# A change to a kernel

A Trainium2 kernel in raw Bass. Each change is traced through the code before it is run; then its result is given, and at the end why.

## The inputs

From the reference program:

~~~python
kernel_name = 'mk_recurrent_d1_jaxref_r8_e8dd9a'
~~~

The reference program's inputs, by name, type and shape:

~~~text
L0_attn_x: float32 [2, 2048, 128]
L0_attn_time_decay: float32 [16, 1]
L0_attn_time_first: float32 [16, 1]
L0_attn_time_mix: float32 [1, 1, 128]
L0_attn_Wk: float32 [128, 128]
L0_attn_Wv: float32 [128, 128]
L0_attn_Wr: float32 [128, 128]
L0_attn_Wo: float32 [128, 128]
L0_ffn_Wg: float32 [128, 8]
L0_ffn_bg: float32 [8]
L0_ffn_W1: float32 [8, 128, 512]
L0_ffn_b1: float32 [8, 512]
L0_ffn_W2: float32 [8, 512, 128]
L0_ffn_b2: float32 [8, 128]
~~~

## The kernel

This version passes the check below. Parts that the changes do not touch are left out, as marked.

~~~python
from contextlib import ExitStack
import concourse.bass as bass
from concourse import mybir
F32 = mybir.dt.float32
BF16 = mybir.dt.bfloat16
F16 = mybir.dt.float16
I32 = mybir.dt.int32
ALU = mybir.AluOpType
ACT = mybir.ActivationFunctionType
AX = mybir.AxisListType
P = 128
BATCH, T = 2, 2048
TOK = BATCH * T
NT = TOK // P
BLK = 512
TPB = BLK // P
NB = TOK // BLK
NBB = NB // BATCH
HEADS = 16
HEAD = P // HEADS
E = 8
HID = 512
HC = HID // P
RING = 8
OUT_RING = 8
HELD = NT
SCATTER_LAG = 5
LAG = 2
DEEP = LAG + 1
W1_RING = 4
BATCHES = [(0, 1), (1, 2)] + [(n, n + 2) for n in range(2, NT, 2)]
BATCH_AT = {first: m for m, (first, end) in enumerate(BATCHES)}
BATCH_OF = [m for m, (first, end) in enumerate(BATCHES) for _ in range(first, end)]
SLOTS = NT + E - 1
TURNS = -(-SLOTS // RING)
NS = TURNS * RING
GROUP = 8
SPARE = NS * P
XLOADS = 8
STAT = 6
LN_EPS = 1e-5
K_EPS = 1e-16
K_CLAMP = 60.0
INV_AFTER = 2 * NBB
EARLY = 3 * NBB
LATE = BATCH * 3 * NBB - EARLY
EXP_AFTER = 9
WARM_UP = 46
TAYLOR = 9
SMALL_DECAY = 0.5
ROUND = 12582912.0
HALF_STEP = 127.0 / 256.0
BQ = E * HC
BK = 3 * BQ
class Steps:
    def __init__(self, eng, sem):
        self.eng, self.sem, self.n = eng, sem, 0
    def link(self, ins, meanwhile=None):
        ins.then_inc(self.sem, 1)
        self.n = self.n + 1
        if meanwhile:
            meanwhile()
        self.eng.wait_ge(self.sem, self.n)
class Picks:
    def __init__(self, eng, name, table, top):
        self.eng, self.name, self.table, self.top = eng, name, table, top
        self.regs, self.vals = [], []
    def fetch_for(self, n):
        if n % GROUP or n >= NS:
            return
        m = n // GROUP
        if m >= 2:
            for r in self.regs[m - 2]:
                self.eng.free_register(r)
        regs = [self.eng.alloc_register(f"{self.name}_{n + i}") for i in range(GROUP)]
        self.eng.load(regs, self.table[0:1, n:n + GROUP])
        self.regs.append(regs)
        self.vals += [self.eng.snap(r, donate=True, min_val=0, max_val=self.top) for r in regs]
    def of(self, n):
        return self.vals[n]
def mixture_kernel(nc, x, time_decay, time_first, time_mix, Wk, Wv, Wr, Wo, Wg, bg, W1, b1, W2, b2, out):
    ctx = ExitStack()
    with ctx:
        def sb(name, shape, dt=F32):
            return ctx.enter_context(nc.sbuf_tensor(name, shape, dt))
        def bank(name):
            return ctx.enter_context(nc.psum_tensor(name, [P, BLK], F32))
        def sem(name):
            return ctx.enter_context(nc.semaphore(name))
        xn_rows = nc.dram_tensor("xn_rows", [TOK, P], F32).ap()
        g_rows = nc.dram_tensor("g_rows", [TOK + SPARE, P], F32).ap()
# ... lines 92 to 96 left out
        kT = sb("kT", [P, TOK])
        vT = sb("vT", [P, TOK])
        rT = sb("rT", [P, TOK])
# ... lines 100 to 127 left out
        a = sb("a", [P, 1])
        ef = sb("ef", [P, 1])
        ident = sb("ident", [P, P])
        before_q = sb("before_q", [P, P], BF16)
# ... lines 132 to 134 left out
        sqrt_eps = sb("sqrt_eps", [P, 1])
        keep = sb("keep", [P, NB])
        stats = sb("stats", [P, NT, STAT])
        msum = sb("msum", [P, NT])
# ... lines 139 to 166 left out
        padrow = sb("padrow", [P, NS])
        iota_f = sb("iota_f", [P, P])
        iota_q = sb("iota_q", [P, P], F16)
        iota_sh = sb("iota_sh", [P, NT], F16)
        tokc = sb("tokc", [P, NT])
        tokc_h = sb("tokc_h", [P, NT, 2], F16)
        ohlo = sb("ohlo", [P, NT, P], F16)
        ohhi_hidif = sb("ohhi_hidif", [P, 2, NT, NT], F16)
        ohhi, is_hi = ohhi_hidif[:, 0, :, :], ohhi_hidif[:, 1, :, :]
        pad_f = sb("pad_f", [P, NS])
        gidx = sb("gidx", [P, NT], I32)
        sidx = sb("sidx", [P, NS], I32)
        lgT_f = lgT[:, :, :].rearrange("p b t -> p (b t)")
        ecmp, match, rcmp = (lgT_f[:, m * NS * E:m * NS * E + n * E].rearrange("p (n e) -> p n e", e=E)
                             for m, n in enumerate((NS, NS, NT)))
        esum = sb("esum", [P, NS])
        etab = sb("etab", [P, NS], I32)
        xg = [sb(f"xg{j}", [P, P]) for j in range(RING)]
        xgT = xn_sb
        w1e = [sb(f"w1e{j}", [P, HID])[:, :] for j in range(W1_RING)]
        gout = [sb(f"gout{j}", [P, P]) for j in range(OUT_RING)]
        z = sb("z", [P, 2, BLK + 1])
        zk, zkv = z[:, 0, :], z[:, 1, :]
        ohhi_f = ohhi_hidif[:, :, :, :].rearrange("p a n s -> p (a n s)").bitcast(F32)
        hidT = [ohhi_f[:, 0:HID], ohhi_f[:, HID:2 * HID], sb("hidT2", [P, HID])[:, :]]
        xnT_f = xnT[:, :, :].rearrange("p b t -> p (b t)")
        rw = [xnT_f[:, m * BLK:(m + 1) * BLK] for m in range(NB)]
        ohlo_f = ohlo[:, :, :].rearrange("p n s -> p (n s)").bitcast(F32)
        den, rden, num, signum = (ohlo_f[:, m * BLK:(m + 1) * BLK] for m in range(4))
        psX, psH0, psH1, psT0, psT1, psY, psS, psG = [bank(f"ps{i}") for i in range(8)]
        psT = [psT0, psT1]
        psH = [psH0, psH1, psT0]
        psK = [psY, psH0, psH1]
        psL = [psH0, psH1]
        psB = [psG, psS]
        psR, psW = psX, psY
        ld_x = [sem(f"ld_x{j}") for j in range(XLOADS)]
        ld_proj = sem("ld_proj")
        ld_small = sem("ld_small")
        ld_w1 = sem("ld_w1")
        ld_w2 = sem("ld_w2")
        ld_dec = sem("ld_dec")
        ld_bias = sem("ld_bias")
        bias_clear = sem("bias_clear")
        ones_ready = sem("ones_ready")
        consts = sem("consts")
        pool_step = sem("pool_step")
        dve_step = sem("dve_step")
        act_step = sem("act_step")
        bias_ready = sem("bias_ready")
        sel_ready = sem("sel_ready")
        dec_ready = sem("dec_ready")
# ... lines 219 to 248 left out
        kvr_ps = sem("kvr_ps")
        kvr_out = sem("kvr_out")
        gathered = [sem(f"gathered{j}") for j in range(RING)]
        scattered = [sem(f"scattered{j}") for j in range(OUT_RING)]
        xgT_ps = sem("xgT_ps")
        layer1_in = sem("layer1_in")
        w1e_in = [sem(f"w1e_in{m}") for m in range(W1_RING)]
        b1T_ps = sem("b1T_ps")
        b1T_ready = sem("b1T_ready")
        hid_ps = sem("hid_ps")
        hid_ready = sem("hid_ready")
        y_ps = sem("y_ps")
        g_ready = sem("g_ready")
        k_capped = sem("k_capped")
        kef_ready = sem("kef_ready")
        k_ready = sem("k_ready")
        rw_ready = sem("rw_ready")
        s_ps = sem("s_ps")
        g_loaded = [sem(f"g_loaded{c}") for c in range(NB)]
        gated = sem("gated")
        prod_ready = sem("prod_ready")
        out_dve = sem("out_dve")
        stored = sem("stored")
        NCONST = 17
        KVR = [(w, c) for b in range(BATCH) for w in range(3) for c in range(b * NBB, (b + 1) * NBB)]
        AFTER_KVR = {pair: m + 1 for m, pair in enumerate(KVR)}
        bank_of = lambda m: psK[m % 3] if m < EARLY else psS
        Y_BANK = [(psG, psY, psT1)[n % 3] for n in range(SLOTS)]
        Y_LAST = [max([m for m in range(n) if Y_BANK[m] is Y_BANK[n]], default=-1) for n in range(SLOTS)]
        S_BANK = [psS, psX] + [psH[n % DEEP] for n in range(SLOTS - DEEP, SLOTS)] + Y_BANK[SLOTS - DEEP:]
        x_v = x.rearrange("b (n p) d -> p (b n) d", p=P)
        out_v = out.rearrange("b (n p) d -> p (b n) d", p=P)
        xn_v = xn_rows.rearrange("(n p) d -> p n d", p=P)
        g_v = g_rows[0:TOK, :].rearrange("(n p) d -> p n d", p=P)
        HALF = HN = NT // 2
        block = ctx.enter_context(nc.Block())
        @block.sync
        def _(sp):
            for j in range(XLOADS):
                tiles = slice(j * NT // XLOADS, (j + 1) * NT // XLOADS)
                sp.dma_start(x_sb[:, tiles, :], x_v[:, tiles, :]).then_inc(ld_x[j], 16)
            for t, w in enumerate((Wk, Wv, Wr, Wo)):
                sp.dma_start(wnat[:, t, :], w).then_inc(ld_proj, 16)
            sp.wait_ge(bias_clear, 1)
            for j in range(TPB):
                sp.dma_start(bgp[j * 32:j * 32 + E, :], bg.rearrange("(e o) -> e o", o=1)).then_inc(ld_bg, 16)
            sp.dma_start(b1_nat[:, :], b1.rearrange("e (c h) -> (e c) h", h=P)).then_inc(ld_bias, 16)
            for j in range(3):
                sp.dma_start(b2_nat[j * BQ:j * BQ + E, :], b2).then_inc(ld_bias, 16)
            sp.wait_ge(ld_small, 16 * 2)
            sp.wait_ge(ld_proj, 16 * 4)
# ... lines 300 to 310 left out
            experts = Picks(sp, "sp_expert", etab, E - 1)
            for n in range(SLOTS):
                experts.fetch_for(n)
                if n >= W1_RING:
# ... lines 315 to 317 left out
            for j in range(OUT_RING):
                sp.wait_ge(scattered[j], 16 * len(range(j, SLOTS, OUT_RING)))
            sp.wait_ge(rw_ready, NB)
            for c in range(NB):
                tiles = slice(c * TPB, (c + 1) * TPB)
                sp.dma_start(g_sb[:, tiles, :], g_v[:, tiles, :]).then_inc(g_loaded[c], 16)
            for c in range(NB):
                sp.wait_ge(out_dve, c + 1)
                sp.dma_start(out_v[:, c * TPB:(c + 1) * TPB, :],
                             g_sb[:, c * TPB:(c + 1) * TPB, :]).then_inc(stored, 16)
            sp.wait_ge(stored, 16 * NB)
        @block.gpsimd
        def _(pool):
# ... lines 331 to 335 left out
            g.affine_select(out=ident[:, :], in_=ident[:, :], compare_op=ALU.not_equal, fill=1.0, base=0,
                            pattern=[[-1, P]], channel_multiplier=1).then_inc(consts, 1)
            g.memset(bgp[:, :], 0.0)
            g.memset(b2_nat[:, :], 0.0).then_inc(bias_clear, 1)
            step.link(g.memset(wgpad[:, :, :], 0.0))
            step.link(g.memset(before_q[:, :], 0.0))
            g.affine_select(out=before_q[:, :], in_=before_q[:, :], compare_op=ALU.is_gt, fill=-1.0 / P, base=0,
                            pattern=[[1, P]], channel_multiplier=-1).then_inc(consts, 1)
            g.memset(ones_q[:, :], 1.0 / P).then_inc(consts, 1)
            step.link(g.memset(keep[:, :], 1.0))
            g.memset(keep[:, :].rearrange("p (b k) -> p b k", b=BATCH)[:, :, 0], 0.0).then_inc(consts, 1)
            g.memset(all_on[:, :], 1.0).then_inc(consts, 1)
            g.memset(xnT[:, :, 0], 0.0).then_inc(consts, 1)
            for n in range(1, TAYLOR + 1):
                last = g.memset(minus_over_n[:, n - 1:n], -1.0 / n)
            last.then_inc(consts, 1)
            g.iota(first[:, :], pattern=[[-1, E]], base=E, channel_multiplier=0,
                   allow_small_or_imprecise_dtypes=True).then_inc(consts, 1)
            step.link(g.iota(iota_f[:, :], pattern=[[1, P]], base=0, channel_multiplier=0,
                             allow_small_or_imprecise_dtypes=True))
            g.tensor_scalar(iota_q[:, :], iota_f[:, :], -1.0 / P, None, ALU.mult).then_inc(consts, 1)
            step.link(g.iota(iota_s[:, :], pattern=[[1, NS]], base=0, channel_multiplier=0,
                             allow_small_or_imprecise_dtypes=True))
            g.tensor_copy(iota_sh[:, :], iota_s[:, 0:NT]).then_inc(consts, 1)
            g.iota(turn[:, :, :], pattern=[[1, NS], [-1, E - 1]], base=0, channel_multiplier=0,
                   allow_small_or_imprecise_dtypes=True).then_inc(consts, 1)
            g.iota(ranks_e[:, :], pattern=[[-1, E]], base=E - 1, channel_multiplier=0,
                   allow_small_or_imprecise_dtypes=True).then_inc(consts, 1)
            step.link(g.iota(row_at[:, :], pattern=[[P, NT]], base=0, channel_multiplier=1,
                             allow_small_or_imprecise_dtypes=True))
            g.tensor_scalar(row_at[:, :], row_at[:, :], 1.0 / P, None, ALU.mult).then_inc(consts, 1)
            g.memset(rexp[:, :], -1.0).then_inc(consts, 1)
            g.memset(tok1[:, :], 0.0).then_inc(consts, 1)
            step.link(g.iota(tokc[:, :], pattern=[[P, NT]], base=-TOK // 2, channel_multiplier=1,
                             allow_small_or_imprecise_dtypes=True))
            g.tensor_copy(tokc_h[:, :, :], tokc[:, :].unsqueeze(2).to_broadcast([P, NT, 2])).then_inc(consts, 1)
            g.iota(padrow[:, :], pattern=[[P, NS]], base=TOK + 1, channel_multiplier=1,
                   allow_small_or_imprecise_dtypes=True).then_inc(consts, 1)
            g.memset(z[:, :, :], 0.0).then_inc(consts, 1)
            pool.wait_ge(ld_small, 16 * 2)
            g.tensor_copy(wgpad[:, :, 0:E], wg[:, :].unsqueeze(1).to_broadcast([P, TPB, E])).then_inc(wg_ready, 1)
            pool.wait_ge(dec_ready, 1)
            step.link(g.tensor_scalar(ydec[:, :], dec[:, :], SMALL_DECAY, None, ALU.min))
            g.tensor_scalar(small[:, :], dec[:, :], SMALL_DECAY, None, ALU.is_le)
            step.link(g.tensor_scalar(ytab[:, :], minus_over_n[:, :], ydec[:, 0:1], None, ALU.mult))
            g.tensor_scalar(large[:, :], small[:, :], -1.0, 1.0, ALU.mult, ALU.add)
            step.link(g.tensor_scalar(ser[:, :], ytab[:, TAYLOR - 1:TAYLOR], 1.0, None, ALU.add))
            for n in range(TAYLOR - 1, 0, -1):
                step.link(g.tensor_scalar(ser[:, :], ser[:, :], ytab[:, n - 1:n], 1.0, ALU.mult, ALU.add))
            g.tensor_tensor(ser[:, :], ser[:, :], small[:, :], ALU.mult)
            step.link(g.tensor_tensor(a_exp[:, :], a_exp[:, :], large[:, :], ALU.mult))
            g.tensor_tensor(a[:, :], a_exp[:, :], ser[:, :], ALU.add).then_inc(decay_ready, 1)
            for k in range(NB):
                if k % NBB == 0:
                    pool.wait_ge(ln_ready, k // NBB + 1)
                for j in range(2):
                    n = k * TPB + j
                    last = g.tensor_scalar(xn_sb[:, n, :], x_sb[:, n, :], rstd[:, n:n + 1], nbias[:, n:n + 1],
                                           ALU.mult, ALU.add)
                last.then_inc(xn_pool, 1)
            def gather(s):
                j = s % RING
                if s >= RING:
                    pool.wait_ge(xgT_ps, BATCH_OF[s - RING] + 1)
                g.indirect_dma_start(xg[j][:, :], None, xn_rows,
                                     bass.IndirectOffsetOnAxis(gidx[:, s:s + 1], 0)).then_inc(gathered[j], 16)
            def scatter(s):
                j = s % OUT_RING
                pool.wait_ge(g_ready, s + 1)
                g.indirect_dma_start(g_rows, bass.IndirectOffsetOnAxis(sidx[:, s:s + 1], 0), gout[j][:, :],
                                     None).then_inc(scattered[j], 16)
            pool.wait_ge(gidx_ready, 1)
            pool.wait_ge(xn_stored, 16 * BATCH)
            for s in range(RING):
                gather(s)
            pool.wait_ge(idx_ready, 1)
            for s in range(SLOTS + SCATTER_LAG):
                if s + RING < NT:
                    gather(s + RING)
# ... lines 415 to 417 left out
        def _(dve):
            v = nc.vector
            step = Steps(dve, dve_step)
            with_stats, normalised = [0], [0]
            def stats_tile():
                n = with_stats[0]
                with_stats[0] += 1
                if n % (NT // XLOADS) == 0:
                    dve.wait_ge(ld_x[n // (NT // XLOADS)], 16)
                return v.bn_stats(stats[:, n, :], x_sb[:, n, :])
            def finish_stats(h, go_on):
                t = slice(h * HALF, (h + 1) * HALF)
                v.tensor_tensor(msum[:, t], stats[:, t, 1], stats[:, t, 4], ALU.add)
                step.link(v.tensor_tensor(mdif[:, t], stats[:, t, 1], stats[:, t, 4], ALU.subtract))
                v.tensor_tensor(var[:, t], stats[:, t, 2], stats[:, t, 5], ALU.add)
                step.link(v.scalar_tensor_tensor(out=newt[:, t], in0=mdif[:, t], scalar=0.25, in1=mdif[:, t],
                                                 op0=ALU.mult, op1=ALU.mult), go_on)
                v.scalar_tensor_tensor(out=var[:, t], in0=var[:, t], scalar=1.0 / P, in1=newt[:, t],
                                       op0=ALU.mult, op1=ALU.add).then_inc(var_ready, 1)
                go_on()
                go_on()
                dve.wait_ge(var_ready, h + 1)
                dve.wait_ge(std_ready, h + 1)
                step.link(v.reciprocal(rstd[:, t], std[:, t]), go_on)
                step.link(v.tensor_tensor(newt[:, t], rstd[:, t], rstd[:, t], ALU.mult), go_on)
                step.link(v.scalar_tensor_tensor(out=newt[:, t], in0=var[:, t], scalar=LN_EPS, in1=newt[:, t],
# ... lines 444 to 451 left out
            def normalise_tile():
                n = own_tiles[normalised[0]]
                normalised[0] += 1
                v.tensor_scalar(xn_sb[:, n, :], x_sb[:, n, :], rstd[:, n:n + 1], nbias[:, n:n + 1],
                                ALU.mult, ALU.add).then_inc(xn_dve, 1)
            def normalise_first_half():
                if normalised[0] < len(own_tiles) // 2:
                    normalise_tile()
            def mix_shifted(k):
                dve.wait_ge(mixed_a, k + 1)
                b, c = divmod(k, NBB)
                if c:
                    dve.wait_ge(xnT_ready, k + 1)
                v.scalar_tensor_tensor(out=xmT[:, k * BLK:(k + 1) * BLK], in0=xnT[:, b, c * BLK:(c + 1) * BLK],
                                       scalar=omt[:, 0:1], in1=xmT[:, k * BLK:(k + 1) * BLK],
                                       op0=ALU.mult, op1=ALU.add).then_inc(xm_ready, 1)
            while with_stats[0] < HALF - TPB:
                stats_tile()
            dve.wait_ge(ld_small, 16 * 2)
            v.tensor_scalar(omt[:, :], tmix[:, :], -1.0, 1.0, ALU.mult, ALU.add).then_inc(omt_ready, 1)
            while with_stats[0] < HALF:
                last = stats_tile()
# ... lines 474 to 483 left out
            def pick_experts(h):
# ... lines 485 to 496 left out
                v.tensor_tensor_scan(cum[:, h, :, :].rearrange("p e n -> p (e n)"),
                                     all_on[:, :],
                                     oh[:, h, :, :].rearrange("p e n -> p (e n)"), 0.0,
                                     ALU.mult, ALU.add).then_inc(oh_ready, 1)
            def place_rows():
                dve.wait_ge(rank_ps, 1)
# ... lines 503 to 510 left out
                step.link(v.scalar_tensor_tensor(out=lo_h[:, :, :], in0=hi_up[:, :].unsqueeze(2).to_broadcast([P, NT, 2]),
                                                 scalar=ROUND, in1=rank[:, :].unsqueeze(2).to_broadcast([P, NT, 2]),
                                                 op0=ALU.subtract, op1=ALU.subtract))
            pairs = lambda a: a.rearrange("p (j two) -> p j two", two=2).unsqueeze(1)
            grid_of = lambda a: a.rearrange("p n (j two) -> p n j two", two=2)
            def rows_onehot(n0, n1):
                shape = [P, n1 - n0, P // 2, 2]
                return v.tensor_tensor(grid_of(ohlo[:, n0:n1, :]), pairs(iota_q[:, :]).to_broadcast(shape),
                                       lo_h[:, n0:n1, :].unsqueeze(2).to_broadcast(shape), ALU.is_equal)
            def split_bias():
                dve.wait_ge(ld_bias, 16 * 4)
                step.link(v.tensor_copy(b2_part[:, 0, :], b2_nat[:, :]))
                step.link(v.tensor_tensor(b2_rest[:, 0, :], b2_nat[:, :], b2_part[:, 0, :], ALU.subtract))
                step.link(v.tensor_copy(b2_part[:, 1, :], b2_rest[:, 0, :]))
                step.link(v.tensor_tensor(b2_rest[:, 1, :], b2_rest[:, 0, :], b2_part[:, 1, :], ALU.subtract))
                step.link(v.tensor_copy(b2_part[:, 2, :], b2_rest[:, 1, :]))
                for j in range(3):
                    rows = slice(j * BQ, (j + 1) * BQ)
                    last = v.tensor_copy(b2_rows[rows, :], b2_part[rows, j, :])
                last.then_inc(bias_ready, 1)
# ... lines 531 to 540 left out
            shape = [P, NT, NT // 2, 2]
            step.link(v.tensor_tensor(grid_of(is_hi), pairs(iota_sh[:, :]).to_broadcast(shape),
                                      hi_h[:, :, :].unsqueeze(2).to_broadcast(shape), ALU.is_equal))
            v.tensor_tensor(grid_of(ohhi), grid_of(is_hi), tokc_h[:, :, :].unsqueeze(2).to_broadcast(shape), ALU.mult)
            rows_onehot(0, HN).then_inc(onehots, 1)
            rows_onehot(HN, HN + HN // 2).then_inc(onehots, 1)
            rows_onehot(HN + HN // 2, NT).then_inc(onehots, 1)
            def diagonal(a):
                return bass.AP(a, 0, [[NS + E - 1, P], [1, NS], [1, E]])
            def cap_keys(b):
                here = slice(b * T, (b + 1) * T)
                dve.wait_ge(kvr_out, AFTER_KVR[0, (b + 1) * NBB - 1])
                v.tensor_scalar(kT[:, here], kT[:, here], K_CLAMP, None, ALU.min).then_inc(k_capped, 1)
            v.tensor_copy(ends[:, :], psR[:, NT * E:NT * E + E])
            step.link(v.tensor_scalar(ends_in[:, :], psR[:, NT * E:NT * E + E], NT - 0.5, None, ALU.min))
            v.tensor_tensor(ecmp[:, :, 0:E - 1], turn[:, :, :], ends_in[:, 0:E - 1].unsqueeze(1).to_broadcast([P, NS, E - 1]),
                            ALU.is_gt).then_inc(turns_ready, 1)
            dve.wait_ge(inv_ps, 1)
            inv = psG[:, 0:NT]
            v.tensor_scalar(gidx[:, :], inv, float(TOK // 2), None, ALU.add).then_inc(gidx_ready, 1)
            dve.wait_ge(turns_ready, 1)
            step.link(v.tensor_reduce(esum[:, :], ecmp[:, :, 0:E - 1], AX.X, ALU.add))
            v.tensor_copy(etab[:, :], esum[:, :]).then_inc(experts_ready, 1)
            v.tensor_tensor(ttab[:, :], iota_s[:, :], esum[:, :], ALU.subtract).then_inc(held_ready, 1)
            v.tensor_scalar(tok1[:, E - 1:E - 1 + NT], inv, float(TOK // 2 + 1), None, ALU.add)
            step.link(v.tensor_tensor(rcmp[:, :, :], row_at[:, :].unsqueeze(2).to_broadcast([P, NT, E]),
                                      ends[:, :].unsqueeze(1).to_broadcast([P, NT, E]), ALU.is_ge))
            step.link(v.tensor_reduce(rexp[:, E - 1:E - 1 + NT], rcmp[:, :, :], AX.X, ALU.add))
            step.link(v.tensor_tensor(match[:, :, :], diagonal(rexp), ranks_e[:, :].unsqueeze(1).to_broadcast([P, NS, E]),
                                      ALU.is_equal))
            step.link(v.tensor_tensor(match[:, :, :], match[:, :, :], diagonal(tok1), ALU.mult))
            step.link(v.tensor_reduce(moved[:, :], match[:, :, :], AX.X, ALU.add))
            step.link(v.scalar_tensor_tensor(out=pad_f[:, :], in0=moved[:, :], scalar=0.0, in1=padrow[:, :],
                                             op0=ALU.is_equal, op1=ALU.mult))
            v.scalar_tensor_tensor(out=sidx[:, :], in0=moved[:, :], scalar=-1.0, in1=pad_f[:, :],
                                   op0=ALU.add, op1=ALU.add).then_inc(idx_ready, 1)
            cap_keys(0)
            mix_shifted(5)
            mix_shifted(6)
            mix_shifted(7)
            def attend(q):
                here = slice(q * BLK, (q + 1) * BLK)
                half_a, half_b = slice(0, BLK // 2), slice(BLK // 2, BLK)
                decay = a[:, 0:1].to_broadcast([P, BLK])
                n0 = step.n
                CARRY, KV, SCAN_K, SCAN_KV, DEN, NUM, RDEN_A, SIGNUM, RDEN_B = range(1, 10)
                v.tensor_scalar(z[:, :, 0:1], z[:, :, BLK:BLK + 1], keep[:, q:q + 1], None,
                                ALU.mult).then_inc(dve_step, 1)
                dve.wait_ge(kvr_out, AFTER_KVR[1, q])
                v.tensor_tensor(vT[:, here], kT[:, here], vT[:, here], ALU.mult).then_inc(dve_step, 1)
                dve.wait_ge(dve_step, n0 + CARRY)
                v.tensor_tensor_scan(zk[:, 1:BLK + 1], decay, kT[:, here], zk[:, 0:1],
                                     ALU.mult, ALU.add).then_inc(dve_step, 1)
                dve.wait_ge(dve_step, n0 + KV)
                v.tensor_tensor_scan(zkv[:, 1:BLK + 1], decay, vT[:, here], zkv[:, 0:1],
                                     ALU.mult, ALU.add).then_inc(dve_step, 1)
                dve.wait_ge(dve_step, n0 + SCAN_K)
                dve.wait_ge(kef_ready, q + 1)
                v.tensor_tensor(den[:, :], kef[:, here], zk[:, 0:BLK], ALU.add).then_inc(dve_step, 1)
                dve.wait_ge(dve_step, n0 + SCAN_KV)
                v.scalar_tensor_tensor(out=num[:, :], in0=vT[:, here], scalar=ef[:, 0:1],
                                       in1=zkv[:, 0:BLK], op0=ALU.mult, op1=ALU.add).then_inc(dve_step, 1)
                dve.wait_ge(dve_step, n0 + DEN)
                v.reciprocal(rden[:, half_a], den[:, half_a]).then_inc(dve_step, 1)
                dve.wait_ge(dve_step, n0 + NUM)
                dve.wait_ge(kvr_out, AFTER_KVR[2, q])
                v.scalar_tensor_tensor(out=signum[:, :], in0=rT[:, here], scalar=1.0, in1=num[:, :],
                                       op0=ALU.add, op1=ALU.mult).then_inc(dve_step, 1)
                v.reciprocal(rden[:, half_b], den[:, half_b]).then_inc(dve_step, 1)
                dve.wait_ge(dve_step, n0 + SIGNUM)
                v.scalar_tensor_tensor(out=rw[q][:, half_a], in0=signum[:, half_a], scalar=0.5,
                                       in1=rden[:, half_a], op0=ALU.mult, op1=ALU.mult)
                dve.wait_ge(dve_step, n0 + RDEN_B)
                v.scalar_tensor_tensor(out=rw[q][:, half_b], in0=signum[:, half_b], scalar=0.5,
                                       in1=rden[:, half_b], op0=ALU.mult, op1=ALU.mult).then_inc(rw_ready, 1)
                step.n = n0 + RDEN_B
            dve.wait_ge(decay_ready, 1)
            for q in range(NB):
                if q == 2:
                    cap_keys(1)
                dve.wait_ge(k_ready, q + 1)
                attend(q)
            for c in range(NB + 1):
                if c < NB:
                    cols = slice(c * TPB, (c + 1) * TPB)
                    dve.wait_ge(s_ps, c + 1)
                    dve.wait_ge(gated, c + 1)
                    v.tensor_tensor(g_sb[:, cols, :], S_BANK[c][:, :].rearrange("p (n d) -> p n d", d=P), g_sb[:, cols, :],
                                    ALU.mult).then_inc(prod_ready, 1)
                if c:
                    cols = slice((c - 1) * TPB, c * TPB)
                    dve.wait_ge(prod_ready, c)
                    v.tensor_tensor(g_sb[:, cols, :], g_sb[:, cols, :], x_sb[:, cols, :],
                                    ALU.add).then_inc(out_dve, 1)
        @block.scalar
        def _(act):
            s = nc.scalar
            act.dma_start(tdec[:, :], time_decay.to_broadcast([HEADS, HEAD])).then_inc(ld_dec, 16)
            act.dma_start(tfir[:, :], time_first.to_broadcast([HEADS, HEAD])).then_inc(ld_dec, 16)
            act.dma_start(tmix[:, :], time_mix.rearrange("a b d -> d (a b)")).then_inc(ld_small, 16)
            act.dma_start(wg[:, :], Wg).then_inc(ld_small, 16)
            def deviation(h):
                t = slice(h * HALF, (h + 1) * HALF)
                act.wait_ge(var_ready, h + 1)
                s.activation(std[:, t], var[:, t], ACT.Sqrt, bias=eps[:, 0:1]).then_inc(std_ready, 1)
            act.wait_ge(consts, 1)
            for j in range(3):
                rows = slice(j * BQ, (j + 1) * BQ)
                s.copy(sel[rows, :, :], ident[rows, j * BQ:j * BQ + E].unsqueeze(2).to_broadcast([BQ, E, P])
                       ).then_inc(sel_ready, 1)
            act.wait_ge(ld_dec, 16 * 2)
            s.activation(dec[:, :], tdec[:, :], ACT.Exp).then_inc(act_step, 1)
            s.activation(ef[:, :], tfir[:, :], ACT.Exp).then_inc(act_step, 1)
            act.wait_ge(act_step, 1)
            s.activation(a_exp[:, :], dec[:, :], ACT.Exp, scale=-1.0).then_inc(dec_ready, 1)
            def normalise(k):
                n = k * TPB + 2
                act.wait_ge(ln_ready, k // NBB + 1)
                s.activation(xn_sb[:, n, :], x_sb[:, n, :], ACT.Identity, bias=nbias[:, n:n + 1],
                             scale=rstd[:, n:n + 1]).then_inc(xn_act, 1)
            def copy_xnT(k):
                b, c = divmod(k, NBB)
                act.wait_ge(xnT_ps, k + 1)
                s.copy(xnT[:, b, 1 + c * BLK:1 + (c + 1) * BLK], psT[k % 2][:, :]).then_inc(xnT_ready, 1)
            def mix_here(k):
                b, c = divmod(k, NBB)
                act.wait_ge(xnT_ready, k + 1)
                s.mul(xmT[:, k * BLK:(k + 1) * BLK], xnT[:, b, 1 + c * BLK:1 + (c + 1) * BLK],
                      tmix[:, 0:1]).then_inc(mixed_a, 1)
            def copy_logits(h):
                act.wait_ge(logits_ps, h + 1)
                s.activation(lgT[:, h, :], psL[h][:, :], ACT.Identity, bias=bgp[:, 0:1]).then_inc(lg_ready, 1)
# ... lines 673 to 684 left out
            copy_xnT(3)
            for k in range(NBB, NB):
                normalise(k)
            act.wait_ge(ld_bg, 16 * TPB)
# ... lines 689 to 699 left out
            act.wait_ge(b1T_ps, 1)
            s.copy(b1T[:, :], psT1[:, 0:BQ]).then_inc(b1T_ready, 1)
            def exp_k(q):
                here = slice(q * BLK, (q + 1) * BLK)
                act.wait_ge(k_capped, q // NBB + 1)
                s.activation(kT[:, here], kT[:, here], ACT.Exp).then_inc(k_ready, 1)
            def scale_k(q):
                here = slice(q * BLK, (q + 1) * BLK)
                act.wait_ge(k_ready, q + 1)
                act.wait_ge(act_step, 2)
                s.activation(kef[:, here], kT[:, here], ACT.Copy, bias=K_EPS, scale=ef[:, 0:1]
                             ).then_inc(kef_ready, 1)
            experts = Picks(act, "act_expert", etab, E - 1)
            def copy_xgT(m):
                first, end = BATCHES[m]
                act.wait_ge(xgT_ps, m + 1)
                s.copy(xgT[:, first % HELD:first % HELD + end - first, :].rearrange("p n t -> p (n t)"),
                       psX[:, 0:(end - first) * P]).then_inc(layer1_in, 1)
            def relu(n):
                act.wait_ge(hid_ps, n + 1)
                for c in range(HC):
                    cols = slice(c * P, (c + 1) * P)
                    last = s.activation(hidT[n % DEEP][:, cols], psH[n % DEEP][:, cols], ACT.Relu,
                                        bias=b1T[:, bass.ds(experts.of(n) * HC + c, 1)])
                last.then_inc(hid_ready, 1)
            def copy_y(n):
                act.wait_ge(y_ps, n + 1)
                if n >= OUT_RING:
                    act.wait_ge(scattered[n % OUT_RING], 16 * (n // OUT_RING))
                s.copy(gout[n % OUT_RING][:, :], Y_BANK[n][:, 0:P]).then_inc(g_ready, 1)
            def copy_kvr(m):
                t, c = KVR[m]
                here = slice(c * BLK, (c + 1) * BLK)
                act.wait_ge(kvr_ps, m + 1)
                ps = bank_of(m)
                if t < 2:
                    s.copy((kT, vT)[t][:, here], ps[:, :]).then_inc(kvr_out, 1)
                else:
                    s.activation(rT[:, here], ps[:, :], ACT.Tanh, scale=0.5).then_inc(kvr_out, 1)
            for m in range(INV_AFTER):
                copy_kvr(m)
# ... lines 741 to 780 left out
        def _(pe):
            t = nc.tensor
            pe.wait_ge(ones_ready, 1)
            for m in range(WARM_UP):
                t.matmul(psS[:, :], ones[:, :], ones[:, 0:1].to_broadcast([P, BLK]), start=True, stop=True)
            pe.wait_ge(consts, NCONST)
            def transposes(k):
                pe.wait_ge(xn_pool, k + 1)
                pe.wait_ge(xn_act, k + 1)
                pe.wait_ge(xn_dve, k + 1)
                if k >= 2:
                    pe.wait_ge(xnT_ready, k - 1)
                for j in range(TPB):
                    last = t.transpose(psT[k % 2][:, j * P:(j + 1) * P], xn_sb[:, k * TPB + j, :], ident[:, :])
                last.then_inc(xnT_ps, 1)
            def logits(k):
                h, j = divmod(k, NBB)
                if k == 0:
                    pe.wait_ge(wg_ready, 1)
                pe.wait_ge(xnT_ready, k + 1)
                last = t.matmul(psL[h][:, :], wgpad[:, :, :].rearrange("p j c -> p (j c)")[:, j * P:(j + 1) * P],
                                xnT[:, h, 1 + j * BLK:1 + (j + 1) * BLK], start=j == 0, stop=j == NBB - 1)
                if j == NBB - 1:
                    last.then_inc(logits_ps, 1)
            def logits_by_token(h):
                pe.wait_ge(lg_ready, h + 1)
                for i in range(TPB):
                    last = t.transpose(psB[h][:, i * P:(i + 1) * P], lgT[:, h, i * P:(i + 1) * P], ident[:, :])
                last.then_inc(gates, 1)
            def ranks():
                EN = E * NT // 2
# ... lines 812 to 828 left out
            def kvr(m):
                w, c = KVR[m]
                if m > EARLY:
                    pe.wait_ge(kvr_out, m)
                elif 3 <= m < EARLY:
                    pe.wait_ge(kvr_out, m - 2)
                pe.wait_ge(xm_ready, c + 1)
                last = t.matmul(bank_of(m)[:, :], wT[:, w, :], xmT[:, c * BLK:(c + 1) * BLK], start=True, stop=True)
                last.then_inc(kvr_ps, 1)
            transposes(0)
# ... lines 839 to 858 left out
            logits_by_token(1)
            pe.wait_ge(xnT_ready, NB)
            pe.wait_ge(ld_bias, 16 * 4)
            t.transpose(psT1[:, 0:BQ], b1_nat[:, :], ident[0:BQ, 0:BQ]).then_inc(b1T_ps, 1)
            pe.wait_ge(wT_ready, 1)
            for m in range(3):
# ... lines 865 to 868 left out
            for upto, tiles in enumerate((range(HN), range(HN, HN + HN // 2), range(HN + HN // 2, NT)), 1):
                pe.wait_ge(onehots, upto)
                for n in tiles:
                    last = t.matmul(psG[:, 0:NT], ohlo[:, n, :], ohhi[:, n, :], start=(n == 0), stop=(n == NT - 1))
            last.then_inc(inv_ps, 1)
            def transpose_rows(m):
                first, end = BATCHES[m]
                if m:
                    pe.wait_ge(layer1_in, m)
                for n in range(first, end):
                    pe.wait_ge(gathered[n % RING], 16 * (n // RING + 1))
                    last = t.transpose(psX[:, (n - first) * P:(n - first + 1) * P], xg[n % RING][:, :], ident[:, :])
                last.then_inc(xgT_ps, 1)
            def layer1(n):
                pe.wait_ge(layer1_in, BATCH_OF[min(n, NT - 1)] + 1)
                pe.wait_ge(w1e_in[n % W1_RING], 16 * (n // W1_RING + 1))
                for c in range(HC):
                    cols = slice(c * P, (c + 1) * P)
                    last = t.matmul(psH[n % DEEP][:, cols], w1e[n % W1_RING][:, cols],
                                    xgT[:, bass.ds(held.of(n), 1), :].rearrange("p o t -> p (o t)"),
                                    start=True, stop=True)
                last.then_inc(hid_ps, 1)
            def layer2(n):
                e = experts.of(n)
                if Y_LAST[n] >= 0:
                    pe.wait_ge(g_ready, Y_LAST[n] + 1)
                t.matmul(Y_BANK[n][:, 0:P], sel[:, bass.ds(e, 1), :].rearrange("p o t -> p (o t)"), b2_rows[:, :],
                         start=True, stop=False)
                pe.wait_ge(hid_ready, n + 1)
                for c in range(HC):
                    cols = slice(c * P, (c + 1) * P)
                    last = t.matmul(Y_BANK[n][:, 0:P], hidT[n % DEEP][:, cols],
                                    w2[:, bass.ds(e * HC + c, 1), :].rearrange("p o d -> p (o d)"),
                                    start=False, stop=c == HC - 1)
                last.then_inc(y_ps, 1)
            def project(q):
                pe.wait_ge(rw_ready, q + 1)
                if q == 0:
                    pe.wait_ge(kvr_out, EARLY + LATE)
                elif q == 1:
                    pe.wait_ge(layer1_in, len(BATCHES))
                elif q > NB - 1 - DEEP:
                    pe.wait_ge(g_ready, SLOTS - NB + q + 1)
                for j in range(TPB):
                    last = t.matmul(S_BANK[q][:, j * P:(j + 1) * P], rw[q][:, j * P:(j + 1) * P], wT[:, 3, :],
                                    start=True, stop=True)
                last.then_inc(s_ps, 1)
            experts = Picks(pe, "pe_expert", etab, E - 1)
            held = Picks(pe, "pe_held", ttab, HELD - 1)
            for m in range(INV_AFTER, EARLY):
                kvr(m)
            transpose_rows(0)
            pe.wait_ge(experts_ready, 1)
            pe.wait_ge(bias_ready, 1)
            pe.wait_ge(sel_ready, 3)
            pe.wait_ge(ld_w2, 16)
            experts.fetch_for(0)
            pe.wait_ge(held_ready, 1)
            held.fetch_for(0)
            for n in range(SLOTS):
                if n + 1 in BATCH_AT:
                    transpose_rows(BATCH_AT[n + 1])
                if n < 2:
                    pe.wait_ge(kvr_out, EARLY - 1 + n)
                if n == LAG:
                    pe.wait_ge(idx_ready, 1)
                layer1(n)
                if n < LATE:
                    kvr(EARLY + n)
                if n >= LAG:
                    layer2(n - LAG)
                experts.fetch_for(n + GROUP // 2)
                held.fetch_for(n + GROUP // 2)
            for n in range(SLOTS - LAG, SLOTS):
                layer2(n)
            for q in range(NB):
                project(q)
_INS = ['L0_attn_x', 'L0_attn_time_decay', 'L0_attn_time_first', 'L0_attn_time_mix', 'L0_attn_Wk', 'L0_attn_Wv',
        'L0_attn_Wr', 'L0_attn_Wo', 'L0_ffn_Wg', 'L0_ffn_bg', 'L0_ffn_W1', 'L0_ffn_b1', 'L0_ffn_W2', 'L0_ffn_b2']
def kernel(**inputs):
# ... lines 949 to 954 left out
    for name in _INS:
        arr = _np.ascontiguousarray(inputs[name])
        arrays[f"in_{name}"] = arr
        args.append(nc.dram_tensor(f"in_{name}", arr.shape, _mybir.dt.from_np(arr.dtype), kind="ExternalInput").ap())
    args.append(nc.dram_tensor("out_x", (BATCH, T, P), F32, kind="ExternalOutput").ap())
# ... lines 960 to 963 left out
~~~

## The check

Each version is built for the chip and then run in the instruction-level simulator with its race detector on. The run must end, and the outputs must be finite and agree with the reference within bounds. A version can fail by a data race, a semaphore race, a deadlock, NaN or inf, wrong values, a read of memory that it has not written, or a refusal by the build. The simulator fills memory that was never written with NaN and refuses most reads of bytes that still belong to an earlier tile.

## Change 1, to the kernel above

~~~diff
--- before.py
+++ after.py
@@ -185,15 +185,18 @@
         xgT = xn_sb
         w1e = [sb(f"w1e{j}", [P, HID])[:, :] for j in range(W1_RING)]
         gout = [sb(f"gout{j}", [P, P]) for j in range(OUT_RING)]
-        z = sb("z", [P, 2, BLK + 1])
-        zk, zkv = z[:, 0, :], z[:, 1, :]
+        zk = sb("zk", [P, BLK + 1])
+        carry = sb("carry", [P, 2])
+        num0 = sb("num0", [P, 1])
+        sig0 = sb("sig0", [P, 1])
         ohhi_f = ohhi_hidif[:, :, :, :].rearrange("p a n s -> p (a n s)").bitcast(F32)
         hidT = [ohhi_f[:, 0:HID], ohhi_f[:, HID:2 * HID], sb("hidT2", [P, HID])[:, :]]
         xnT_f = xnT[:, :, :].rearrange("p b t -> p (b t)")
         rw = [xnT_f[:, m * BLK:(m + 1) * BLK] for m in range(NB)]
         ohlo_f = ohlo[:, :, :].rearrange("p n s -> p (n s)").bitcast(F32)
-        den, rden, num, signum = (ohlo_f[:, m * BLK:(m + 1) * BLK] for m in range(4))
+        den, rden = (ohlo_f[:, m * BLK:(m + 1) * BLK] for m in range(2))
         psX, psH0, psH1, psT0, psT1, psY, psS, psG = [bank(f"ps{i}") for i in range(8)]
+        decay_ps, num = psG[:, 0:1], psG[:, 1:BLK]
         psT = [psT0, psT1]
         psH = [psH0, psH1, psT0]
         psK = [psY, psH0, psH1]
@@ -273,9 +276,9 @@
         KVR = [(w, c) for b in range(BATCH) for w in range(3) for c in range(b * NBB, (b + 1) * NBB)]
         AFTER_KVR = {pair: m + 1 for m, pair in enumerate(KVR)}
         bank_of = lambda m: psK[m % 3] if m < EARLY else psS
-        Y_BANK = [(psG, psY, psT1)[n % 3] for n in range(SLOTS)]
+        Y_BANK = [(psY, psT1)[n % 2] if n < LATE + 2 else (psS, psY, psT1)[n % 3] for n in range(SLOTS)]
         Y_LAST = [max([m for m in range(n) if Y_BANK[m] is Y_BANK[n]], default=-1) for n in range(SLOTS)]
-        S_BANK = [psS, psX] + [psH[n % DEEP] for n in range(SLOTS - DEEP, SLOTS)] + Y_BANK[SLOTS - DEEP:]
+        S_BANK = [psG, psX] + [psH[n % DEEP] for n in range(SLOTS - DEEP, SLOTS)] + Y_BANK[SLOTS - DEEP:]
         x_v = x.rearrange("b (n p) d -> p (b n) d", p=P)
         out_v = out.rearrange("b (n p) d -> p (b n) d", p=P)
         xn_v = xn_rows.rearrange("(n p) d -> p n d", p=P)
@@ -371,7 +374,7 @@
             g.tensor_copy(tokc_h[:, :, :], tokc[:, :].unsqueeze(2).to_broadcast([P, NT, 2])).then_inc(consts, 1)
             g.iota(padrow[:, :], pattern=[[P, NS]], base=TOK + 1, channel_multiplier=1,
                    allow_small_or_imprecise_dtypes=True).then_inc(consts, 1)
-            g.memset(z[:, :, :], 0.0).then_inc(consts, 1)
+            g.memset(zk[:, :], 0.0).then_inc(consts, 1)
             pool.wait_ge(ld_small, 16 * 2)
             g.tensor_copy(wgpad[:, :, 0:E], wg[:, :].unsqueeze(1).to_broadcast([P, TPB, E])).then_inc(wg_ready, 1)
             pool.wait_ge(dec_ready, 1)
@@ -580,41 +583,56 @@
             mix_shifted(7)
             def attend(q):
                 here = slice(q * BLK, (q + 1) * BLK)
-                half_a, half_b = slice(0, BLK // 2), slice(BLK // 2, BLK)
-                decay = a[:, 0:1].to_broadcast([P, BLK])
+                c0, c1 = q * BLK, (q + 1) * BLK
+                half_a, half_b = slice(1, BLK // 2), slice(BLK // 2, BLK)
+                decay = lambda n: decay_ps.to_broadcast([P, n])
+                was, now = carry[:, q % 2:q % 2 + 1], carry[:, (q + 1) % 2:(q + 1) % 2 + 1]
                 n0 = step.n
-                CARRY, KV, SCAN_K, SCAN_KV, DEN, NUM, RDEN_A, SIGNUM, RDEN_B = range(1, 10)
-                v.tensor_scalar(z[:, :, 0:1], z[:, :, BLK:BLK + 1], keep[:, q:q + 1], None,
+                CARRY, KV, SCAN_K, SCAN_KV, NUM0, DEN, NOW, SIG0, NUM, RDEN_A, SIGNUM, RDEN_B = range(1, 13)
+                if q % NBB == 0:
+                    v.memset(was, 0.0)
+                v.tensor_scalar(zk[:, 0:1], zk[:, BLK:BLK + 1], keep[:, q:q + 1], None,
                                 ALU.mult).then_inc(dve_step, 1)
                 dve.wait_ge(kvr_out, AFTER_KVR[1, q])
                 v.tensor_tensor(vT[:, here], kT[:, here], vT[:, here], ALU.mult).then_inc(dve_step, 1)
                 dve.wait_ge(dve_step, n0 + CARRY)
-                v.tensor_tensor_scan(zk[:, 1:BLK + 1], decay, kT[:, here], zk[:, 0:1],
+                v.tensor_tensor_scan(zk[:, 1:BLK + 1], decay(BLK), kT[:, here], zk[:, 0:1],
                                      ALU.mult, ALU.add).then_inc(dve_step, 1)
                 dve.wait_ge(dve_step, n0 + KV)
-                v.tensor_tensor_scan(zkv[:, 1:BLK + 1], decay, vT[:, here], zkv[:, 0:1],
+                v.tensor_tensor_scan(num, decay(BLK - 1), vT[:, c0:c1 - 1], 0.0 if q % NBB == 0 else was,
                                      ALU.mult, ALU.add).then_inc(dve_step, 1)
+                v.scalar_tensor_tensor(out=num0[:, :], in0=vT[:, c0:c0 + 1], scalar=ef[:, 0:1], in1=was,
+                                       op0=ALU.mult, op1=ALU.add).then_inc(dve_step, 1)
                 dve.wait_ge(dve_step, n0 + SCAN_K)
                 dve.wait_ge(kef_ready, q + 1)
                 v.tensor_tensor(den[:, :], kef[:, here], zk[:, 0:BLK], ALU.add).then_inc(dve_step, 1)
                 dve.wait_ge(dve_step, n0 + SCAN_KV)
-                v.scalar_tensor_tensor(out=num[:, :], in0=vT[:, here], scalar=ef[:, 0:1],
-                                       in1=zkv[:, 0:BLK], op0=ALU.mult, op1=ALU.add).then_inc(dve_step, 1)
-                dve.wait_ge(dve_step, n0 + DEN)
-                v.reciprocal(rden[:, half_a], den[:, half_a]).then_inc(dve_step, 1)
+                v.scalar_tensor_tensor(out=now, in0=num[:, BLK - 2:BLK - 1], scalar=a[:, 0:1], in1=vT[:, c1 - 1:c1],
+                                       op0=ALU.mult, op1=ALU.add).then_inc(dve_step, 1)
+                dve.wait_ge(dve_step, n0 + NUM0)
+                dve.wait_ge(kvr_out, AFTER_KVR[2, q])
+                v.scalar_tensor_tensor(out=sig0[:, :], in0=rT[:, c0:c0 + 1], scalar=1.0, in1=num0[:, :],
+                                       op0=ALU.add, op1=ALU.mult).then_inc(dve_step, 1)
+                dve.wait_ge(dve_step, n0 + NOW)
+                v.scalar_tensor_tensor(out=num, in0=vT[:, c0 + 1:c1], scalar=ef[:, 0:1],
+                                       in1=num, op0=ALU.mult, op1=ALU.add).then_inc(dve_step, 1)
+                v.reciprocal(rden[:, 0:BLK // 2], den[:, 0:BLK // 2]).then_inc(dve_step, 1)
                 dve.wait_ge(dve_step, n0 + NUM)
-                dve.wait_ge(kvr_out, AFTER_KVR[2, q])
-                v.scalar_tensor_tensor(out=signum[:, :], in0=rT[:, here], scalar=1.0, in1=num[:, :],
+                v.scalar_tensor_tensor(out=num, in0=rT[:, c0 + 1:c1], scalar=1.0, in1=num,
                                        op0=ALU.add, op1=ALU.mult).then_inc(dve_step, 1)
                 v.reciprocal(rden[:, half_b], den[:, half_b]).then_inc(dve_step, 1)
                 dve.wait_ge(dve_step, n0 + SIGNUM)
-                v.scalar_tensor_tensor(out=rw[q][:, half_a], in0=signum[:, half_a], scalar=0.5,
+                v.scalar_tensor_tensor(out=rw[q][:, half_a], in0=num[:, 0:BLK // 2 - 1], scalar=0.5,
                                        in1=rden[:, half_a], op0=ALU.mult, op1=ALU.mult)
+                v.scalar_tensor_tensor(out=rw[q][:, 0:1], in0=sig0[:, :], scalar=0.5,
+                                       in1=rden[:, 0:1], op0=ALU.mult, op1=ALU.mult)
                 dve.wait_ge(dve_step, n0 + RDEN_B)
-                v.scalar_tensor_tensor(out=rw[q][:, half_b], in0=signum[:, half_b], scalar=0.5,
+                v.scalar_tensor_tensor(out=rw[q][:, half_b], in0=num[:, BLK // 2 - 1:BLK - 1], scalar=0.5,
                                        in1=rden[:, half_b], op0=ALU.mult, op1=ALU.mult).then_inc(rw_ready, 1)
+                dve.wait_ge(rw_ready, q + 1)
                 step.n = n0 + RDEN_B
             dve.wait_ge(decay_ready, 1)
+            step.link(v.tensor_copy(decay_ps, a[:, :]))
             for q in range(NB):
                 if q == 2:
                     cap_keys(1)
@@ -890,6 +908,8 @@
                 last.then_inc(hid_ps, 1)
             def layer2(n):
                 e = experts.of(n)
+                if Y_LAST[n] < 0:
+                    pe.wait_ge(kvr_out, EARLY + min(n, LATE))
                 if Y_LAST[n] >= 0:
                     pe.wait_ge(g_ready, Y_LAST[n] + 1)
                 t.matmul(Y_BANK[n][:, 0:P], sel[:, bass.ds(e, 1), :].rearrange("p o t -> p (o t)"), b2_rows[:, :],
@@ -904,7 +924,7 @@
             def project(q):
                 pe.wait_ge(rw_ready, q + 1)
                 if q == 0:
-                    pe.wait_ge(kvr_out, EARLY + LATE)
+                    pe.wait_ge(rw_ready, NB)
                 elif q == 1:
                     pe.wait_ge(layer1_in, len(BATCHES))
                 elif q > NB - 1 - DEEP:
~~~

### Trace

1. Hunks in order.
 - SBUF: `z` [P,2,513] goes. `zk` [P,513], `carry` [P,2], `num0` and `sig0` [P,1] come in. `den` and `rden` stay in `ohlo_f`. `decay_ps, num = psG[:, 0:1], psG[:, 1:BLK]` put the decay and the numerator in bank psG.
 - `Y_BANK` becomes two banks for n < 14, then (psS, psY, psT1). `S_BANK[0]` becomes psG.
 - Pool memset covers `zk`.
 - `attend` is rewritten with 12 counted steps, a `was`/`now` carry and a closing `rw_ready` wait. A linked copy of `a` into `decay_ps` precedes the loop.
 - `layer2` gains a `kvr_out` wait for the first use of a bank. `project(0)` waits `rw_ready` NB in place of `kvr_out` 24.

2. Constants: NT=32, SLOTS=39, EARLY=12, LATE=12, NB=8, NBB=4. The `zk` memset still carries the one `consts` increment that `z` had, so NCONST 17 stands. Per-partition bytes go from 4104 to 2052+8+4+4, a shrink.

3. Are the step numbers right? Increments in program order are: zk carry 1, vT product 2, zk scan 3, num scan 4, num0 5, den 6, now 7, sig0 8, num 9, first reciprocal 10, signum 11, second reciprocal 12. The names in `range(1, 13)` follow exactly that order. `step.n = n0 + RDEN_B` advances by 12. The preceding `step.link` adds one to both the semaphore and `step.n`, so n0 is in step with the semaphore.

4. Are values read before they land? The Trainium skill warns that VectorE queue order does not make a same-engine read-after-write safe. The num scan and num0 read vT after the wait for 2. den reads zk after 3. `now` reads num[510] after 4. sig0 reads num0 after 5. `num` is rewritten after the wait for 7, so `now` has taken the old value. The first reciprocal also follows that wait, which covers den at 6. signum waits for 9. The half_a product and column 0 wait for 11, covering rden at 10 and sig0 at 8. half_b waits for 12. Each producer has a completed wait.

5. The memset of `was` carries no increment; is it seen by num0? It precedes the zk carry on the strict FIFO VectorE queue, and `dve.wait_ge(dve_step, n0 + CARRY)` then KV stand before num0, with other instructions between. At q=4 `was` is carry[:,0], last written as `now` at q=3 ((3+1)%2=0); `dve.wait_ge(rw_ready, 4)` ended q=3, so the overwrite is ordered. For q=1, `was` is carry[:,1], written by q=0 as (0+1)%2=1. q=5 reads column 1 from q=4. The parity closes.

6. Arithmetic. Old: Z_0=carry, Z_{i+1}=a·Z_i+kv_i, num_i=ef·kv_i+Z_i. New scan over vT[c0:c1-1], 511 wide, gives num[j]=Z_{j+1}. num0=ef·kv_0+was is i=0. `now`=a·num[510]+kv_511=a·Z_511+kv_511=Z_512. Then num[j]+=ef·kv_{j+1}, and rT[c0+1:c1] is 511 wide. Output: half_a is columns 1..255 against num[0:255], 255 each; column 0 comes from sig0; half_b is 256..511 against num[255:511], 256 each. At q=0 and 4 the initial is 0.0 and `was` is zero, as `keep` did. `zk` at q=0 multiplies a memset zero; later it reads column 512 of its own scan. All 512 columns are covered once.

7. Are the operands legal? PSUM writes are fp32. At most one tensor input may come from PSUM: the zk scan has decay (PSUM) and kT; the num scan has decay and vT, with the initial in SBUF or immediate; `now` has num and vT with pointer a; the num update has vT and num; signum has rT and num; the products have num and rden. One each. The in-place update uses identical positions. The partitions all start at 0. The PSUM views stay inside one 2 KiB bank: 4 + 511·4 = 2048 bytes.

8. Who else touches psG while VectorE owns it? The inverse matmuls finish before `dve.wait_ge(inv_ps, 1)`; the VectorE reads of `inv` (gidx, tok1) precede many linked steps before the decay copy. `logits_by_token(0)` into psB[0]=psG is issued before those inverse matmuls. Y_BANK no longer names psG. The next TensorE writer is `project(0)`, which waits `rw_ready` 8; that is incremented by the last half_b product, the last VectorE access of num. So no overlap. Could this wait be circular? `attend` needs kvr_out, kef_ready and k_ready, none of which needs `project`.

9. The Y banks. n=0 psY, 1 psT1, ..., 12 psY, 13 psT1, 14 psT1 (14%3=2), 15 psS, 16 psY. First uses: n=0 waits kvr_out 12, and psY was last a kvr bank at m=9, so it is drained. n=1 waits 13; psT1 was read by the b1T copy, earlier on ScalarE than those copies. n=15 waits 12+min(15,12)=24; psS's last kvr is m=23, so it is drained. Is 24 reachable? kvr(23) is issued at loop n=11, `layer2(15)` at n=17. The ScalarE loop that places copy_kvr(23) is left out; TensorE's own order has no cycle.

10. Tightness: `layer2(14)` needs g_ready 14, that is copy_y(13), since Y_LAST[14]=13. `layer2(13)` was issued at n=15 and `layer1(16)` precedes `layer2(14)`. A cycle would need copy_y(13) behind relu(17) on ScalarE. The code that interleaves relu and copy_y is left out. A lag of 2 or 3 slots is safe. For n=2..13 the wait is copy_y(n-2), looser by one slot. n=16 waits copy_y(12), also easy. copy_y(13) itself needs scatter(5), which follows g_ready 6 and gathers whose waits are for batches long transposed. No cycle appears in printed lines.

11. The project banks: q=0 psG, q=1 psX with its layer1_in wait, q=2..4 psH, whose relu reads finished before hid_ready in the last layer2 calls. q=5,6,7 use Y_BANK[36..38] = psS, psY, psT1 and wait g_ready 37, 38, 39, matching copy_y(36..38). Dropping kvr_out 24 from q=0 is harmless, since psS now belongs to q=5 and `layer2(15)` waited 24.

12. The `kvr_out` wait for rT now precedes sig0, a few instructions earlier than before. ScalarE's copies need nothing from the VectorE steps between, so nothing new can block. `decay_ps` is written after `decay_ready` and linked before its first broadcast read.

13. Forecast: no race, width error or illegal operand is found. The riskiest new access is VectorE's use of psG as working space before `project(0)` writes it, closed by `pe.wait_ge(rw_ready, NB)`. The remaining doubt is ScalarE's unseen interleaving against the tight bank reuse at n=14. The version should pass.

Verdict before the run: it passes the check (chance of passing: 86 in 100).

### Result

The version passed the check. It also gave the right result on a Trainium2 chip.

## Why change 1 passed

A near version failed with a data race:

~~~text
RaceCondition: Single-core race (core 0)
READ(carry) without proper synchronization with prior op WRITE(carry) which is DVE instruction #121, but this READ is only synchronized with DVE instructions through #120.
Prior Instruction I-1022 : DVE Memset out=[dt.float32@carry_set:[[2, 128], [1, 1]]] mode=Const constant=0 
[cut]
~~~

From that version to this one:

~~~diff
--- before.py
+++ after.py
@@ -590,10 +590,10 @@
                 n0 = step.n
                 CARRY, KV, SCAN_K, SCAN_KV, NUM0, DEN, NOW, SIG0, NUM, RDEN_A, SIGNUM, RDEN_B = range(1, 13)
+                if q % NBB == 0:
+                    v.memset(was, 0.0)
                 v.tensor_scalar(zk[:, 0:1], zk[:, BLK:BLK + 1], keep[:, q:q + 1], None,
                                 ALU.mult).then_inc(dve_step, 1)
                 dve.wait_ge(kvr_out, AFTER_KVR[1, q])
                 v.tensor_tensor(vT[:, here], kT[:, here], vT[:, here], ALU.mult).then_inc(dve_step, 1)
-                if q % NBB == 0:
-                    v.memset(was, 0.0)
                 dve.wait_ge(dve_step, n0 + CARRY)
                 v.tensor_tensor_scan(zk[:, 1:BLK + 1], decay(BLK), kT[:, here], zk[:, 0:1],
~~~

The easiest place to break is the carry column. At q = 0 and q = 4, `v.memset(was, 0.0)` has no increment of its own, and num0 reads `was` through `in1=was`. The num scan takes the immediate 0.0 there, so it does not read it. Before num0, `attend` has waited on `dve_step` only for CARRY and KV.

In the passing version the memset stands ahead of the zk carry, so both waited increments come from later instructions on the same queue. In the near version it stood after the vT product, which posts KV, the last count num0 waits for. The message fits: the prior write is a Memset, `DVE instruction #121`, and the read is synchronised only through #120, likely the vT product. The reader is likely num0.

The deciding rule, taken from the message, is that a wait covers an instruction only through an increment posted at or after it on its queue. For the chip, the Trainium skill's VectorE page says one intervening DVE op removes the stale read it measured. Both scans stood between memset and num0, so harm from the near version there is unproven and not run.

The psG reuse also holds: `pe.wait_ge(rw_ready, NB)` keeps `project(0)` out until the last half_b product. The bank schedule and 511-wide slices recount correctly.

The trace in hindsight. The forecast was right. Step 5 decided it: it noticed that the memset carries no increment and tied it to the CARRY and KV waits that follow. It did not say that the place before the vT product is what matters, and step 13 named psG, not `carry`, as the riskiest access. Step 10 rested on left-out ScalarE interleaving of relu and copy_y; step 9 on the unseen placing of copy_kvr(23); step 8 on the unseen call of `logits_by_token(0)`. The passing run settles those doubts for the simulator, and the correct chip result agrees for the run made there.

To carry over. When an instruction without an increment is added to a hand-counted VectorE sequence, check that it stands at or before the instruction whose increment is the last one its reader waits for.
